# A change to a kernel

A Trainium2 kernel in Tile for eight cores. Each change is traced through the code before it is run; then its result is given, and at the end why.

## The inputs

From the reference program:

~~~python
kernel_name = 'mk_decoder_postln_d1_seqx_r4_f4fd8a'
~~~

The reference program's inputs, by name, type and shape, before any split over the cores:

~~~text
x: bfloat16 [4, 512, 512]
fside_BxS2xS2_0: bfloat16 [4, 512, 512]
ctx_1024: bfloat16 [4, 512, 256]
L0_attn_Wqkv: bfloat16 [512, 1536]
L0_attn_bqkv: bfloat16 [1536]
L0_attn_Wo: bfloat16 [512, 512]
L0_attn_bo: bfloat16 [512]
L0_ffn_gate_w: bfloat16 [16, 512]
L0_ffn_expert_bias: bfloat16 [16]
L0_ffn_w1: bfloat16 [16, 512, 352]
L0_ffn_w2: bfloat16 [16, 352, 512]
L0_ffn_w3: bfloat16 [16, 512, 352]
L0_ffn_sw1: bfloat16 [512, 704]
L0_ffn_sw2: bfloat16 [704, 512]
L0_ffn_sw3: bfloat16 [512, 704]
~~~

## The kernel

This version passes the check below.

~~~python
import numpy as np
import concourse.bass as bass
from concourse import mybir
from concourse.dve_ops import TENSOR_MUL_SAT
from concourse.masks import make_identity
BF = mybir.dt.bfloat16
F32 = mybir.dt.float32
F16 = mybir.dt.float16
OP = mybir.AluOpType
AF = mybir.ActivationFunctionType
AX = mybir.AxisListType
MAGIC = 1536.0
EPS_Q = 1e-6
FMAX = 3.4028234e38
GROUPS = [list(range(8))]
def input_shard_spec():
    b = ("core_a", "core_b")
    return {"x": (b, None, None), "fside_BxS2xS2_0": (b, None, None), "ctx_1024": (b, None, None)}
class K:
    def __init__(self, tc, ins, outs):
        self.tc, self.nc, self.ins, self.out = tc, tc.nc, ins, outs[0]
        self.n = 0
    def ps(self, shape, dt=F32, tag="ps", bufs=None):
        self.n += 1
        kw = {} if bufs is None else {"bufs": bufs}
        return self.psum.tile(shape, dt, tag=tag, name=f"ps{self.n}", **kw)
    def t(self, shape, dt, name, bufs=None, tag=None):
        self.n += 1
        kw = {} if bufs is None else {"bufs": bufs}
        return self.pool.tile(shape, dt, name=f"{name}_{self.n}", tag=tag or f"{name}_{self.n}", **kw)
    def copy(self, out, in_, eng):
        if eng == "v":
            self.nc.vector.tensor_copy(out, in_)
        else:
            self.nc.scalar.activation(out, in_, AF.Copy)
    def ag(self, o, i):
        tc = self.tc
        with tc.collective(replica_groups=GROUPS, shared_outs=[o], sems=1) as cc:
            (recv,) = cc.sems
            inc = cc.remote_dma_broadcast_einops(o, i, remote_sem=recv, repeat="R p f -> S p R f")
            cc.wait_inc(recv, 16, acquire=[o])
def kernel(tc, ins, outs):
    nc = tc.nc
    k = K(tc, ins, outs)
    V, S, G, T = nc.vector, nc.scalar, nc.gpsimd, nc.tensor
    out = outs[0]
    import ml_dtypes
    pp = np.arange(128)[:, None]
    ii = np.arange(128)[None, :]
    hm01 = np.zeros((2, 128, 2, 128), np.float32)
    hmneg = np.zeros((2, 128, 2, 128), np.float32)
    for h in range(2):
        own, oth = pp <= ii, pp <= ii + h - 1
        hm01[h] = np.stack([own, oth], 1)
        hmneg[h] = np.where(np.stack([own.T, oth.T], 1), 0.0, -30000.0)
    hm = np.stack([hm01, hmneg], 1).astype(ml_dtypes.bfloat16)
    mask_d = nc.inline_tensor(hm, name="cmask")
    cst_b = np.concatenate([np.broadcast_to(np.arange(256)[None], (128, 256)), (pp < ii)], 1)
    cstb_d = nc.inline_tensor(cst_b.astype(ml_dtypes.bfloat16), name="cstb")
    cst_f = np.concatenate([pp + 128 * np.arange(8)[None], np.broadcast_to(-2.4e-7 * np.arange(16)[None], (128, 16))], 1)
    cstf_d = nc.inline_tensor(cst_f.astype(np.float32), name="cstf")
    pid = nc.sync.partition_id()
    par = pid % 2
    order = tc.manual_schedule(engines={mybir.EngineType.PE, mybir.EngineType.SP})
    with order, tc.sbuf_pool(name="sb", bufs=1) as pool:
        k.pool = pool
        psA = tc.psum_pool(name="psA", bufs=2)
        k.psum = psA.__enter__()
        ps2 = lambda shape, dt=F32: k.ps(shape, dt, "s2", 3)
        t, ps = k.t, k.ps
        xk = t([128, 4, 512], BF, "xk", tag="xk")
        xv = ins["x"].rearrange("b (t p two) d -> (b two) p t d", two=2, p=128)
        nc.sync.dma_start(out=xk[:, 0:2, :], in_=xv[bass.ds(par, 1)].rearrange("o p t d -> p (o t) d"))
        nc.sync.dma_start(out=xk[:, 2:4, :], in_=xv[bass.ds(1 - par, 1)].rearrange("o p t d -> p (o t) d"))
        xo = xk[:, 0:2, :]
        wqkv = t([128, 4, 1536], BF, "wqkv", tag="T16")
        wq_v = ins["L0_attn_Wqkv"][:].rearrange("(c p) n -> p c n", p=128)
        for c in range(3):
            nc.sync.dma_start(out=wqkv[:, :, 512 * c : 512 * c + 512], in_=wq_v[:, :, 512 * c : 512 * c + 512])
        b12 = t([12, 128], BF, "b12")
        nc.scalar.dma_start(out=b12[:], in_=ins["L0_attn_bqkv"][:].rearrange("(c p) -> c p", p=128))
        bv = t([1, 512], BF, "bv")
        nc.scalar.dma_start(out=bv[:], in_=ins["L0_attn_bqkv"][1024:1536].rearrange("(o n) -> o n", o=1))
        bo = t([1, 512], BF, "bo")
        nc.scalar.dma_start(out=bo[:], in_=ins["L0_attn_bo"][:].rearrange("(o n) -> o n", o=1))
        mask = t([128, 2, 2, 128], BF, "mask")
        nc.sync.dma_start(out=mask[:], in_=mask_d[bass.ds(par, 1)].rearrange("o m p a n -> p (o m) a n"))
        wo = t([128, 4, 512], BF, "wo", tag="T4d")
        nc.sync.dma_start(out=wo[:], in_=ins["L0_attn_Wo"][:].rearrange("(c p) n -> p c n", p=128))
        w1q = t([128, 4, 512], BF, "w1q", tag="w1q")
        nc.sync.dma_start(out=w1q[:], in_=ins["fside_BxS2xS2_0"][0].rearrange("(c p) n -> p c n", p=128))
        w2q = t([128, 4, 256], BF, "w2q")
        nc.sync.dma_start(out=w2q[:], in_=ins["ctx_1024"][0].rearrange("(c p) n -> p c n", p=128))
        pair0 = nc.vector.partition_id() // 2 * 2
        gw = t([16, 512], BF, "gw")
        nc.scalar.dma_start(out=gw[:], in_=ins["L0_ffn_gate_w"][:])
        cstb = t([128, 384], BF, "cstb")
        nc.scalar.dma_start(out=cstb[:], in_=cstb_d[:])
        cstf = t([128, 24], F32, "cstf")
        nc.scalar.dma_start(out=cstf[:], in_=cstf_d[:])
        iota, triu, slotid = cstb[:, 0:256], cstb[:, 256:384], cstf[:, 0:8]
        eb = t([1, 16], BF, "eb")
        nc.scalar.dma_start(out=eb[:], in_=ins["L0_ffn_expert_bias"][:].rearrange("(o n) -> o n", o=1))
        SW1 = t([128, 4, 704], BF, "SW1")
        SW3 = t([128, 4, 704], BF, "SW3")
        SW2 = t([128, 6, 512], BF, "SW2")
        nc.sync.dma_start(out=SW1[:], in_=ins["L0_ffn_sw1"][:].rearrange("(c p) n -> p c n", p=128))
        nc.sync.dma_start(out=SW3[:], in_=ins["L0_ffn_sw3"][:].rearrange("(c p) n -> p c n", p=128))
        nc.sync.dma_start(out=SW2[:, 0:5, :], in_=ins["L0_ffn_sw2"][0:640, :].rearrange("(c p) n -> p c n", p=128))
        nc.sync.dma_start(out=SW2[0:64, 5, :], in_=ins["L0_ffn_sw2"][640:704, :])
        W1, W3 = {}, {}
        W2 = t([128, 8, 3, 512], BF, "W2", tag="W2")
        G.memset(W2[0:32, :, 2, :], 0.0)
        def load_w13(e, gate=None):
            W1[e] = t([128, 4, 352], BF, "W1", bufs=12, tag="W1")
            W3[e] = t([128, 4, 352], BF, "W3", bufs=12, tag="W3")
            if gate is not None:
                V.tensor_copy(W1[e][0:1, 0, 0:1], gate)
            nc.sync.dma_start(out=W1[e][:], in_=ins["L0_ffn_w1"][e].rearrange("(c p) i -> p c i", p=128))
            nc.sync.dma_start(out=W3[e][:], in_=ins["L0_ffn_w3"][e].rearrange("(c p) i -> p c i", p=128))
        def load_w2(e):
            nc.sync.dma_start(out=W2[:, e % 8, 0:2, :], in_=ins["L0_ffn_w2"][e][0:256, :].rearrange("(c p) d -> p c d", p=128))
            nc.sync.dma_start(out=W2[32:128, e % 8, 2, :], in_=ins["L0_ffn_w2"][e][256:352, :])
        def load_group(g, gate=None):
            for e in range(4 * g, 4 * g + 4):
                load_w13(e, gate if e == 4 * g else None)
                if g < 2:
                    load_w2(e)
        load_group(0)
        idb = t([128, 128], BF, "idb")
        make_identity(nc, idb[:])
        idf = t([128, 128], F32, "idf")
        make_identity(nc, idf[:])
        idh = t([128, 128], F16, "idh")
        make_identity(nc, idh[:])
        onesr = t([1, 128], BF, "onesr")
        V.memset(onesr[:], 1.0)
        onesf = t([128, 128], F32, "onesf")
        V.memset(onesf[:], 1.0)
        onesb = t([128, 128], BF, "onesb")
        G.memset(onesb[:], 1.0)
        zer = t([128, 128], BF, "zer")
        G.memset(zer[:], 0.0)
        epsln = t([128, 1], F32, "epsln")
        V.memset(epsln[:], 1e-5)
        dmy = t([1, 8], F32, "dmy")
        def act_table(i, func, after):
            S.activation(dmy[0:1, i : i + 1], after, func, scale=0.0)
        magic = t([128, 1], F32, "magic")
        V.memset(magic[:], MAGIC)
        wz = t([128, 512], BF, "wz", tag="wr")
        V.memset(wz[:], 0.0)
        def warm(n, rhs=None, lhsT=None, bank=None):
            if n == 0:
                return
            rhs = wz[:] if rhs is None else rhs
            p_ = k.ps([128, 512], F32, "wm", 1) if bank is None else bank
            for _ in range(n):
                T.matmul(p_[:, 0 : rhs.free_size()], lhsT=idb[:] if lhsT is None else lhsT, rhs=rhs, start=True, stop=True)
        warm(9, lhsT=wz[:, 0:128], bank=ps([128, 512]))
        bT = t([128, 12], F32, "bT")
        p_ = ps([128, 12], BF)
        T.transpose(p_[:], b12[:], idb[0:12, 0:12])
        V.tensor_copy(bT[:], p_[:])
        xT = t([128, 4, 512], BF, "xT", tag="T4b")
        for jj in range(2):
            for c2 in range(2):
                p_ = ps([128, 2, 2, 128], BF)
                for ci in range(2):
                    for j in range(2):
                        c = 2 * c2 + ci
                        T.transpose(p_[:, ci, j, :], xk[:, 2 * jj + j, 128 * c : 128 * c + 128], idb[:])
                k.copy(xT[:, 2 * c2 : 2 * c2 + 2, 256 * jj : 256 * jj + 256], p_[:].rearrange("p c j n -> p c (j n)"), "v" if c2 else "s")
        qT = t([128, 4, 256], BF, "qT", tag="hq0")
        kT = t([128, 4, 512], BF, "kT", tag="T4c")
        va = t([128, 4, 16, 33], BF, "va", tag="T7")
        V.memset(va[:, :, :, 32:33], 1.0)
        sc_q = 1.0 / float(np.sqrt(32.0))
        def qk_proj(c):
            p_ = ps([128, 256])
            for d in range(4):
                T.matmul(p_[:], lhsT=wqkv[:, d, 128 * c : 128 * c + 128], rhs=xT[:, d, 0:256], start=d == 0, stop=d == 3)
            V.tensor_scalar(qT[:, c, :], p_[:], bT[:, c : c + 1], sc_q, OP.add, OP.mult)
            p_ = ps([128, 512])
            for d in range(4):
                T.matmul(p_[:], lhsT=wqkv[:, d, 512 + 128 * c : 512 + 128 * c + 128], rhs=xT[:, d, :], start=d == 0, stop=d == 3)
            if c % 2:
                V.tensor_scalar(kT[:, c, :], p_[:], bT[:, 4 + c : 5 + c], None, OP.add)
            else:
                S.activation(kT[:, c, :], p_[:], AF.Identity, bias=bT[:, 4 + c : 5 + c])
        def v_proj(j):
            p_ = ps([128, 512])
            for d in range(4):
                T.matmul(p_[:], lhsT=xT[:, d, 128 * j : 128 * j + 128], rhs=wqkv[:, d, 1024:1536], start=d == 0, stop=False)
            T.matmul(p_[:], lhsT=onesr[:], rhs=bv[:], start=False, stop=True)
            V.tensor_copy(va[:, j, :, 0:32], p_[:].rearrange("p (h n) -> p h n", h=16))
        ao = t([128, 2, 16, 32], BF, "ao", tag="ao")
        rl = t([128, 2, 16], F32, "rl")
        m01 = mask[:, 0]
        pts = {}
        def scores(c, cc):
            for rp in range(2):
                s_ = ps2([128, 2, 512])
                for ri in range(2):
                    r = 32 * (2 * rp + ri)
                    for a in range(2):
                        T.matmul(s_[:, ri, 256 * a : 256 * a + 256], lhsT=kT[r : r + 32, c, 256 * a : 256 * a + 128], rhs=qT[r : r + 32, c, :], start=True, stop=True)
                pt = t([128, 2, 2, 2, 128], BF, "pt1", bufs=3 if c == 2 else 4, tag="y" if c == 2 else "pt1")
                S.activation(pt[:].rearrange("p r a b n -> p r (a b n)"), s_[:], AF.Exp)
                V.tensor_tensor(pt[:, :, :, 0, :], pt[:, :, :, 0, :], m01.unsqueeze(1).to_broadcast([128, 2, 2, 128]), OP.mult)
                pts[(c, rp)] = pt
        def late(cp):
            for rp in range(2):
                s_ = ps2([128, 2, 2, 2, 128])
                for ri in range(2):
                    r = 32 * (2 * rp + ri)
                    for ci in range(2):
                        for a in range(2):
                            c = 2 * cp + ci
                            T.matmul(s_[:, ri, ci, a, :], lhsT=kT[r : r + 32, c, 256 * a + 128 : 256 * a + 256], rhs=qT[r : r + 32, c, 128:256], start=True, stop=True)
                pt = t([128, 2, 2, 2, 128], BF, "pt2", bufs=3, tag="pt2")
                S.activation(pt[:].rearrange("p r c a n -> p (r c a n)"), s_[:].rearrange("p r c a n -> p (r c a n)"), AF.Exp)
                v = pt[:].rearrange("p r c a n -> p (r c) a n")
                V.tensor_tensor(v, v, m01.unsqueeze(1).to_broadcast([128, 4, 2, 128]), OP.mult)
                pts[("l", cp, rp)] = pt
        def av(cp, fill=0):
            for tt in range(2):
                if fill:
                    warm(fill, bank=ps([128, 512]))
                o_ = ps([128, 8, 33])
                for hh in range(8):
                    ci, rr = hh // 4, hh % 4
                    h = 8 * cp + hh
                    p1, p2 = pts[(2 * cp + ci, rr // 2)], pts[("l", cp, rr // 2)]
                    blocks = [(p1[:, rr % 2, a, tt, :], va[:, 2 * a, h, :]) for a in range(2)]
                    if tt:
                        blocks += [(p2[:, rr % 2, ci, a, :], va[:, 2 * a + 1, h, :]) for a in range(2)]
                    for i, (l_, r_) in enumerate(blocks):
                        T.matmul(o_[:, hh, :], lhsT=l_, rhs=r_, start=i == 0, stop=i == len(blocks) - 1)
                rv_ = rl[:, tt, 8 * cp : 8 * cp + 8]
                V.reciprocal(rv_, o_[:, :, 32])
                V.tensor_tensor(ao[:, tt, 8 * cp : 8 * cp + 8, :], o_[:, :, 0:32], rv_.unsqueeze(2).to_broadcast([128, 8, 32]), OP.mult)
        qk_proj(0)
        qk_proj(1)
        scores(0, 0)
        scores(1, 0)
        v_proj(0)
        v_proj(2)
        late(0)
        v_proj(1)
        v_proj(3)
        qk_proj(2)
        scores(2, 1)
        qk_proj(3)
        scores(3, 1)
        av(0)
        wmx = [t([128, 512], BF, "wmxa", tag="xqT"), t([128, 256], BF, "wmxb")]
        wab = t([128, 4, 512], BF, "wab", tag="T4b")
        U16 = mybir.dt.uint16
        for i, (w_, n) in enumerate(((w1q, 512), (w2q, 256))):
            V.tensor_scalar(wab[:, :, 0:n].bitcast(U16), w_[:].bitcast(U16), 0x7FFF, None, OP.bitwise_and)
            V.tensor_tensor(wab[:, 0:2, 0:n], wab[:, 0:2, 0:n], wab[:, 2:4, 0:n], OP.max)
            V.tensor_tensor(wmx[i][:], wab[:, 0, 0:n], wab[:, 1, 0:n], OP.max)
        late(1)
        aoT = t([128, 4, 256], BF, "aoT", tag="aoT")
        def ao_flip(c2):
            p_ = ps([128, 2, 2, 128], BF)
            for ci in range(2):
                for j in range(2):
                    T.transpose(p_[:, ci, j, :], ao[:, j].rearrange("p h n -> p (h n)")[:, 128 * (2 * c2 + ci) : 128 * (2 * c2 + ci) + 128], idb[:])
            k.copy(aoT[:, 2 * c2 : 2 * c2 + 2, :], p_[:].rearrange("p c j n -> p c (j n)"), "v")
        ao_flip(0)
        av(1, 3)
        warm(3, bank=ps([128, 512]))
        def attention_true_max():
            for tt in range(2):
                nj = 2 * (tt + 1)
                for h in range(16):
                    c, r = h // 4, 32 * (h % 4)
                    s_ = ps([128, nj, 128])
                    n = 0
                    for jb in range(tt + 1):
                        for a in range(2):
                            T.matmul(s_[:, n, :], lhsT=qT[r : r + 32, c, 128 * tt : 128 * tt + 128], rhs=kT[r : r + 32, c, 256 * a + 128 * jb : 256 * a + 128 * jb + 128], start=True, stop=True)
                            n += 1
                    sm = t([128, 4, 128], F32, "sm", bufs=4, tag="pt1")
                    if tt:
                        V.tensor_copy(sm[:, 0:2, :], s_[:, 0:2, :])
                    V.tensor_tensor(sm[:, nj - 2 : nj, :], s_[:, nj - 2 : nj, :], mask[:, 1], OP.add)
                    nm = t([128, 1], F32, "nm", bufs=2, tag="nm")
                    V.tensor_reduce(nm[:], sm[:, 0:nj, :], AX.XY, OP.max, negate=True)
                    pe = t([128, 4, 128], BF, "pe", bufs=4, tag="pt1")
                    S.activation(pe[:, 0:nj, :], sm[:, 0:nj, :], AF.Exp, bias=nm[:])
                    pt_ = ps([128, 4, 128], BF)
                    for j in range(nj):
                        T.transpose(pt_[:, j, :], pe[:, j, :], idb[:])
                    pt = t([128, 4, 128], BF, "ptf", bufs=3, tag="pt2")
                    V.tensor_copy(pt[:, 0:nj, :], pt_[:, 0:nj, :])
                    o_ = ps([128, 33])
                    for j in range(nj):
                        T.matmul(o_[:], lhsT=pt[:, j, :], rhs=va[:, 2 * (j % 2) + j // 2, h, :], start=j == 0, stop=j == nj - 1)
                    rs = t([128, 1], F32, "rs", bufs=2, tag="rs")
                    V.reciprocal(rs[:], o_[:, 32:33])
                    V.tensor_scalar(ao[:, tt, h, :], o_[:, 0:32], rs[:], None, OP.mult)
        psA.__exit__(None, None, None)
        psB = tc.psum_pool(name="psB", bufs=7)
        k.psum = psB.__enter__()
        flag = t([1, 1], mybir.dt.int32, "flag")
        act_table(0, AF.Sqrt, pts[("l", 1, 1)][0:1, 0, 0, 0, 0:1])
        def layernorm(src, dst, tagn):
            for i in range(2):
                st = t([128, 6], F32, "lnst", bufs=2, tag="lnst")
                mv = t([128, 2], F32, "lnmv", bufs=2, tag="lnmv")
                sd = t([128, 1], F32, "lnsd", bufs=2, tag="lnsd")
                rstd = t([128, 1], F32, "lnr", bufs=2, tag="lnr")
                V.bn_stats(st[:], src[i])
                V.bn_aggr(mv[:], st[:])
                S.activation(sd[:], mv[:, 1:2], AF.Sqrt, bias=epsln[:])
                V.reciprocal(rstd[:], sd[:])
                if i == 0:
                    nmr = t([128, 1], F32, "lnm", bufs=2, tag="lnm")
                    V.scalar_tensor_tensor(nmr[:], mv[:, 0:1], -1.0, rstd[:], OP.mult, OP.mult)
                    S.activation(dst[i], src[i], AF.Identity, bias=nmr[:], scale=rstd[:])
                else:
                    V.tensor_scalar(dst[i], src[i], mv[:, 0:1], rstd[:], OP.subtract, OP.mult)
        def amax_tok(src, nch, dst, cols):
            for i in range(2):
                p_ = ps([128, nch, 128])
                for c in range(nch):
                    T.transpose(p_[:, c, :], src[i][:, 128 * c : 128 * c + 128], idf[:])
                V.tensor_reduce(cols[:, i, :], p_[:], AX.X, OP.max, apply_absolute_value=True)
            V.tensor_tensor(dst, cols[:, 0, :], cols[:, 1, :], OP.max)
        cols1 = t([128, 2, 4], F32, "cols1")
        x1 = t([128, 2, 512], F32, "x1", tag="x1")
        send1 = t([128, 4], F32, "send1")
        def post_attn(mid=lambda: None):
            pp_ = [ps([128, 512]) for _ in range(2)]
            st = t([128, 2, 6], F32, "pst", bufs=2, tag="pst")
            mv = t([128, 2, 2], F32, "pmv", bufs=2, tag="pmv")
            sd = t([128, 2, 2], F32, "psd", bufs=2, tag="psd")
            nmr = t([128, 1], F32, "lnm", bufs=2, tag="lnm")
            for tt in range(2):
                T.matmul(pp_[tt][:], lhsT=idb[:], rhs=xo[:, tt, :], start=True, stop=False)
                T.matmul(pp_[tt][:], lhsT=onesr[:], rhs=bo[:], start=False, stop=False)
                for c in range(4):
                    T.matmul(pp_[tt][:], lhsT=aoT[:, c, 128 * tt : 128 * tt + 128], rhs=wo[:, c, :], start=False, stop=c == 3)
                V.bn_stats(st[:, tt, :], pp_[tt][:])
                V.bn_aggr(mv[:, tt, :], st[:, tt, :])
                S.activation(sd[:, tt, 0:1], mv[:, tt, 1:2], AF.Sqrt, bias=epsln[:])
                if tt == 0:
                    V.reciprocal(sd[:, 0, 1:2], sd[:, 0, 0:1])
                    V.scalar_tensor_tensor(nmr[:], mv[:, 0, 0:1], -1.0, sd[:, 0, 1:2], OP.mult, OP.mult)
                    S.activation(x1[:, 0, :], pp_[0][:], AF.Identity, bias=nmr[:], scale=sd[:, 0, 1:2])
                    mid()
            V.reciprocal(sd[:, 1, 1:2], sd[:, 1, 0:1])
            V.tensor_scalar(x1[:, 1, :], pp_[1][:], mv[:, 1, 0:1], sd[:, 1, 1:2], OP.subtract, OP.mult)
            amax_tok([x1[:, 0, :], x1[:, 1, :]], 4, send1[:], cols1)
        rwi = t([128, 6], F32, "rwi")
        def w_max(i, lo, hi):
            p_ = ps([128, hi - lo, 128], BF)
            for c in range(hi - lo):
                T.transpose(p_[:, c, :], wmx[i][:, 128 * c : 128 * c + 128], idb[:])
            V.tensor_reduce(rwi[:, lo:hi], p_[:], AX.X, OP.max, apply_absolute_value=True)
        def early():
            ok = t([128, 32], F32, "ok")
            okc = t([128, 1], F32, "okc")
            rlf = rl[:].rearrange("p a h -> p (a h)")
            V.tensor_scalar(ok[:], rlf, 1e20, None, OP.is_lt)
            V.scalar_tensor_tensor(ok[:], rlf, 1e-30, ok[:], OP.is_gt, OP.mult)
            V.tensor_reduce(okc[:], ok[:], AX.X, OP.add)
            okc_.append(okc)
        def mid():
            w_max(0, 0, 4)
            okp = ps([1, 1])
            T.matmul(okp[:], lhsT=okc_[0][:], rhs=onesf[:, 0:1], start=True, stop=True)
            V.tensor_scalar(flag[:], okp[:], 4095.5, None, OP.is_lt)
        okc_ = []
        with tc.manual_schedule(engines={mybir.EngineType.DVE, mybir.EngineType.Activation}):
            ao_flip(1)
            early()
            post_attn(mid)
        rw1, rw2 = rwi[:, 0:4], rwi[:, 4:6]
        def w_inv(lo, hi):
            V.tensor_scalar(rwi[:, lo:hi], rwi[:, lo:hi], EPS_Q, None, OP.max)
            V.reciprocal(rwi[:, lo:hi], rwi[:, lo:hi])
        w_inv(0, 4)
        bad = nc.values_load(flag[0:1, 0:1], engines=[mybir.EngineType.PE, mybir.EngineType.DVE, mybir.EngineType.Activation, mybir.EngineType.Pool, mybir.EngineType.SP], min_val=0, max_val=1)
        with tc.If(bad > 0, preferred_fallthrough_block=False):
            attention_true_max()
            ao_flip(0)
            ao_flip(1)
            post_attn()
            warm(10, bank=ps([128, 512]))
        def bcast_row(col, n, eng, tagn="dg"):
            p_ = ps([128, n, 128])
            dg = t([128, 4, 128], F32, tagn, bufs=1, tag=tagn)
            for c in range(0, n, 2):
                if eng is V:
                    V.tensor_tensor(dg[:, c : c + 2, :], idf[:].unsqueeze(1).to_broadcast([128, 2, 128]), col[:, c : c + 2].unsqueeze(2).to_broadcast([128, 2, 128]), OP.mult)
                else:
                    for i in range(c, c + 2):
                        S.activation(dg[:, i, :], idf[:], AF.Copy, scale=col[:, i : i + 1])
                T.matmul(p_[:, c : c + 2, :], lhsT=onesf[:], rhs=dg[:, c : c + 2, :], start=True, stop=True)
            return p_[:].rearrange("p a b -> p (a b)")
        def smooth_quant(xs_in, wq, rw, nd, tagn, send, gate_group, post=None):
            nch = nd // 128
            allm = t([128, 8, nch], F32, f"allm{tagn}")
            k.ag(allm[:], send[:])
            ax = t([128, nch], F32, f"ax{tagn}")
            V.tensor_tensor(ax[:], allm[:, bass.ds(pair0, 1), :].rearrange("p o c -> p (o c)"), allm[:, bass.ds(pair0 + 1, 1), :].rearrange("p o c -> p (o c)"), OP.max)
            raw = t([128, nch], F32, f"raw{tagn}")
            V.scalar_tensor_tensor(raw[:], ax[:], EPS_Q, rw, OP.max, OP.mult)
            sv = t([128, nch], F32, f"sv{tagn}")
            S.activation(sv[:], raw[:], AF.Sqrt)
            V.tensor_scalar(sv[:], sv[:], EPS_Q, None, OP.max)
            rv = t([128, nch], F32, f"rv{tagn}")
            V.reciprocal(rv[:], sv[:])
            s_row = bcast_row(sv, nch, V)
            r_row = bcast_row(rv, nch, S, "dg2")
            load_group(gate_group, allm[0:1, 0, 0:1])
            rrow = t([128, nd], F32, "rrow", tag="wr")
            S.activation(rrow[:], r_row, AF.Copy)
            scales = t([128, 6], F32, f"scl{tagn}")
            invs = t([128, 6], F32, f"inv{tagn}")
            mxs = t([128, 6], F32, f"mxs{tagn}")
            xqT = t([128, nch, 2, 128], BF, f"xqT{tagn}", tag="xqT")
            wqT = t([128, nch, 4, 128], BF, f"wqT{tagn}", tag="xk")
            ys, qs = {}, {}
            def scaled(i):
                if i < 4:
                    ys[i] = t([128, nd], F32, "y", bufs=3, tag="y")
                    V.tensor_tensor(ys[i][:], wq[:, i, :], s_row, OP.mult)
                else:
                    ys[i] = t([128, nd], F32, "yx", tag=f"hq{i - 4}")
                    G.tensor_tensor(ys[i][:], xs_in[i - 4], rrow[:], OP.mult)
            def row_max(i):
                c = slice(i, i + 1)
                V.tensor_reduce(mxs[:, c], ys[i][:], AX.X, OP.max, apply_absolute_value=True)
                V.tensor_scalar(scales[:, c], mxs[:, c], EPS_Q, 1.0 / 127.0, OP.max, OP.mult)
                V.reciprocal(invs[:, c], scales[:, c])
            def quant(i, nwarm):
                q = t([128, nd], F16, "q", bufs=3, tag="q")
                S.activation(q[:], ys[i][:], AF.Identity, bias=magic[:], scale=invs[:, i : i + 1])
                p_ = ps([128, nch, 128], F16)
                for c in range(nch):
                    T.transpose(p_[:, c, :], q[:, 128 * c : 128 * c + 128], idh[:])
                qs[i] = p_
                warm(nwarm, q[:], idh[:])
            def unmagic(i, eng):
                dst = wqT[:, :, i, :] if i < 4 else xqT[:, :, i - 4, :]
                if eng is S:
                    S.activation(dst, qs[i][:], AF.Copy, bias=-MAGIC)
                else:
                    V.tensor_scalar(dst, qs[i][:], -MAGIC, None, OP.add)
            dgw = t([128, 4, 128], F32, "dgw", tag="dg")
            wrow = []
            def w_diag(i):
                G.tensor_scalar(dgw[:, i, :], idf[:], scales[:, i : i + 1], None, OP.mult)
            def w_bcast(i):
                if not wrow:
                    wrow.append(ps([128, 4, 128]))
                T.matmul(wrow[0][:, i : i + 2, :], lhsT=onesf[:], rhs=dgw[:, i : i + 2, :], start=True, stop=True)
            scaled(4)
            scaled(5)
            scaled(0)
            row_max(0)
            quant(0, 2)
            w_diag(0)
            scaled(1)
            row_max(1)
            quant(1, 2)
            w_diag(1)
            unmagic(0, S)
            scaled(2)
            row_max(2)
            quant(2, 2)
            w_diag(2)
            unmagic(1, V)
            scaled(3)
            row_max(3)
            quant(3, 1)
            w_diag(3)
            unmagic(2, S)
            row_max(4)
            quant(4, 0)
            row_max(5)
            w_bcast(0)
            quant(5, 0)
            w_bcast(2)
            unmagic(3, V)
            unmagic(4, S)
            unmagic(5, V)
            wr = t([128, 512], F32, "wr", tag="wr")
            S.activation(wr[:], wrow[0][:].rearrange("p a b -> p (a b)"), AF.Copy)
            if tagn == "1":
                act_table(1, AF.Silu, wr[0:1, 0:1])
            hs = []
            for i in range(2):
                p_ = ps([128, 512])
                for c in range(nch):
                    T.matmul(p_[:], lhsT=xqT[:, c, i, :], rhs=wqT[:, c].rearrange("p a b -> p (a b)"), start=c == 0, stop=c == nch - 1)
                h_ = t([128, 512], F32, f"hq{i}", tag=f"hq{i}")
                V.scalar_tensor_tensor(h_[:], p_[:], scales[:, 4 + i : 5 + i], wr[:], OP.mult, OP.mult)
                hs.append(h_)
                if post is not None:
                    post(i, h_)
            return hs
        order2 = tc.manual_schedule(engines={mybir.EngineType.DVE, mybir.EngineType.Activation})
        order2.__enter__()
        h1 = smooth_quant([x1[:, 0, :], x1[:, 1, :]], w1q, rw1, 512, "1", send1, 1)
        a = t([128, 2, 256], F32, "a", tag="aoT")
        for i in range(2):
            sg = t([128, 256], F32, "sg", bufs=2, tag="sg")
            S.activation(sg[:], h1[i][:, 0:256], AF.Silu)
            V.tensor_tensor(a[:, i, :], sg[:], h1[i][:, 256:512], OP.mult)
        act_table(2, AF.Sqrt, sg[0:1, 0:1])
        send2 = t([128, 2], F32, "send2")
        cols2 = t([128, 2, 2], F32, "cols2")
        amax_tok([a[:, 0, :], a[:, 1, :]], 2, send2[:], cols2)
        w_max(1, 4, 6)
        w_inv(4, 6)
        gwT = t([128, 4, 16], BF, "gwT")
        p_ = ps([128, 4, 16], BF)
        for c in range(4):
            T.transpose(p_[:, c, :], gw[:, 128 * c : 128 * c + 128], idb[0:16, 0:16])
        V.tensor_copy(gwT[:], p_[:])
        ebr = t([128, 16], F32, "ebr")
        p_ = ps([128, 16])
        T.matmul(p_[:], lhsT=onesr[:], rhs=eb[:], start=True, stop=True)
        V.tensor_tensor(ebr[:], p_[:], cstf[:, 8:24], OP.add)
        x2p = t([128, 2, 512], F32, "x2p", tag="T4b")
        x2 = t([128, 2, 512], F32, "x2", tag="T4d")
        x2T = t([128, 4, 256], BF, "x2T", tag="w1q")
        x2L = t([128, 4, 256], BF, "x2L", tag="T4c")
        gm = t([128, 2, 8], F32, "gm")
        V.memset(gm[:], -1e30)
        offB = t([128, 17], F32, "offB")
        V.memset(offB[:, 16:17], 1e9)
        ln2 = {}
        def flip(src, dst, j, eng):
            p_ = ps([128, 4, 128], BF)
            for c in range(4):
                T.transpose(p_[:, c, :], src[:, j, 128 * c : 128 * c + 128], idb[:])
            k.copy(dst[:, :, 128 * j : 128 * j + 128], p_[:], eng)
        def post2(i, h_):
            if i == 1:
                ln2["xh"] = xh = t([128, 2, 512], BF, "xh", tag="hq0")
                mv, sd, rstd = ln2[0]
                V.reciprocal(rstd[:], sd[:])
                nmr = t([128, 1], F32, "lnm", bufs=2, tag="lnm")
                V.scalar_tensor_tensor(nmr[:], mv[:, 0:1], -1.0, rstd[:], OP.mult, OP.mult)
                S.activation(x2[:, 0, :], x2p[:, 0, :], AF.Identity, bias=nmr[:], scale=rstd[:])
                S.activation(xh[:, 0, :], x2[:, 0, :], AF.Copy)
            st = t([128, 6], F32, "lnst", bufs=2, tag="lnst")
            mv = t([128, 2], F32, "lnmv", bufs=2, tag="lnmv")
            sd = t([128, 1], F32, "lnsd", bufs=2, tag="lnsd")
            rstd = t([128, 1], F32, "lnr", bufs=2, tag="lnr")
            V.tensor_tensor(x2p[:, i, :], h_[:], x1[:, i, :], OP.add)
            V.bn_stats(st[:], x2p[:, i, :])
            V.bn_aggr(mv[:], st[:])
            S.activation(sd[:], mv[:, 1:2], AF.Sqrt, bias=epsln[:])
            ln2[i] = (mv, sd, rstd)
            if i == 1:
                ln2["xl"] = xl = t([128, 2, 512], BF, "xl", tag="hq1")
                V.tensor_tensor(xl[:, 0, :], x2[:, 0, :], xh[:, 0, :], OP.subtract)
                V.reciprocal(rstd[:], sd[:])
                V.tensor_scalar(x2[:, 1, :], x2p[:, 1, :], mv[:, 0:1], rstd[:], OP.subtract, OP.mult)
                S.activation(xh[:, 1, :], x2[:, 1, :], AF.Copy)
                act_table(3, AF.Sigmoid, xh[0:1, 1, 0:1])
        smooth_quant([a[:, 0, :], a[:, 1, :]], w2q, rw2, 256, "2", send2, 2, post2)
        xh, xl = ln2["xh"], ln2["xl"]
        flip(xh, x2T, 0, "v")
        flip(xl, x2L, 0, "v")
        V.tensor_tensor(xl[:, 1, :], x2[:, 1, :], xh[:, 1, :], OP.subtract)
        flip(xh, x2T, 1, "v")
        flip(xl, x2L, 1, "v")
        lg = ps([128, 2, 16])
        for j in range(2):
            for n, src in enumerate((x2T, x2L)):
                for c in range(4):
                    T.matmul(lg[:, j, :], lhsT=src[:, c, 128 * j : 128 * j + 128], rhs=gwT[:, c, :], start=n == 0 and c == 0, stop=n == 1 and c == 3)
        sc = t([128, 2, 16], F32, "sc")
        S.activation(sc[:], lg[:], AF.Sigmoid)
        act_table(4, AF.Silu, sc[0:1, 0, 0:1])
        scb = t([128, 2, 16], F32, "scb")
        V.tensor_tensor(scb[:], sc[:], ebr[:].unsqueeze(1).to_broadcast([128, 2, 16]), OP.add)
        V.tensor_reduce(gm[:, :, 0:4], scb[:].rearrange("p t (g e) -> p t g e", g=4), AX.X, OP.max)
        top = t([128, 2, 8], F32, "top")
        gsel = t([128, 2, 4], F32, "gsel")
        msk = t([128, 2, 16], F32, "msk")
        top4 = t([128, 2, 8], F32, "top4")
        for j in range(2):
            V.max(top[:, j, :], gm[:, j, :])
            V.tensor_scalar(gsel[:, j, :], gm[:, j, 0:4], top[:, j, 1:2], 1.0, OP.is_ge, OP.subtract)
        V.scalar_tensor_tensor(
            msk[:].rearrange("p t (g e) -> p (t g) e", g=4),
            gsel[:].rearrange("p t g -> p (t g)").unsqueeze(2).to_broadcast([128, 8, 4]),
            1e30,
            scb[:].rearrange("p t (g e) -> p (t g) e", g=4),
            OP.mult,
            OP.add,
        )
        selb = t([128, 2, 32], BF, "selb")
        nsel = t([128, 2, 16], F32, "nsel")
        for j in range(2):
            V.max(top4[:, j, :], msk[:, j, :])
            V.tensor_scalar(selb[:, j, 0:16], msk[:, j, :], top4[:, j, 3:4], None, OP.is_ge)
        ci = t([128, 2, 16], F32, "ci")
        for j in range(2):
            V.tensor_tensor_scan(ci[:, j, :], onesf[:, 0:16], selb[:, j, 0:16], 0.0, OP.mult, OP.add)
        V.tensor_tensor(selb[:, :, 16:32], ci[:], selb[:, :, 0:16], OP.subtract)
        V.tensor_scalar(nsel[:], selb[:, :, 0:16], -1000.0, 1000.0, OP.mult, OP.add)
        U = [ps([128, 2, 256]) for _ in range(3)] + [k.ps([128, 2, 256], F32, "wm", 1)]
        Y = [ps([128, 2, 256]) for _ in range(2)]
        flat = lambda b: b[:].rearrange("p a b -> p (a b)")
        nu = [0]
        def next_u():
            nu[0] += 1
            return U[(nu[0] - 1) % 4]
        def up_shared(c):
            n = 128 if c < 5 else 64
            u = next_u()
            for m, w in ((0, SW1), (1, SW3)):
                for d in range(4):
                    T.matmul(u[0:n, m, :], lhsT=w[:, d, 128 * c : 128 * c + n], rhs=x2T[:, d, :], start=d == 0, stop=d == 3)
            h_ = t([128, 256], BF, "hc", bufs=3, tag="pt2")
            sg = t([128, 256], BF, "sgc", bufs=3, tag="q")
            S.activation(sg[0:n], u[0:n, 0, :], AF.Silu)
            return h_[0:n], u[0:n, 1, :], sg[0:n], c
        def mul_shared(h_, u, sg, c):
            V.tensor_tensor(h_, u, sg, OP.mult)
        def down_shared(h_, u, sg, c):
            n = 128 if c < 5 else 64
            for j in range(2):
                T.matmul(flat(Y[j]), lhsT=h_[:, 128 * j : 128 * j + 128], rhs=SW2[0:n, c, :], start=c == 0, stop=c == 5)
        sh = [up_shared(0), up_shared(1)]
        mul_shared(*sh[0])
        cp = ps([128, 64])
        T.matmul(cp[:, 0:16], lhsT=triu, rhs=selb[:, 0, 0:16], start=True, stop=True)
        T.matmul(cp[:, 16:32], lhsT=onesb[:], rhs=selb[:, 0, 0:16], start=True, stop=False)
        T.matmul(cp[:, 16:32], lhsT=triu, rhs=selb[:, 1, 0:16], start=False, stop=True)
        for j in range(2):
            T.matmul(cp[:, 32:64], lhsT=onesb[:], rhs=selb[:, j, :], start=j == 0, stop=j == 1)
        I32 = mybir.dt.int32
        offi = t([1, 16], I32, "offi")
        cnti = t([1, 16], I32, "cnti")
        rk = t([128, 2, 16], F32, "rk")
        V.tensor_scalar(offi[:], cp[0:1, 48:64], 1024.0, None, OP.min)
        V.tensor_tensor(rk[:], cp[:, 0:32].rearrange("p (j e) -> p j e", j=2), nsel[:], OP.add)
        ET = mybir.EngineType
        why = "clamped when it is computed"
        _, offs = nc.values_load_multi_w_load_instructions(offi[0:1, 1:16], engines=[ET.DVE, ET.Activation, ET.Pool], min_val=0, max_val=1024, skip_runtime_bounds_check_because=why)
        win = lambda e: slice(0, 256) if e == 0 else bass.ds(offs[e - 1], 256)
        V.tensor_scalar(cnti[:], cp[0:1, 32:48], 1.0, 256.0, OP.max, OP.min)
        V.tensor_copy(offB[:, 0:16], cp[:, 48:64])
        P = [t([128, 1280], BF, "P0", tag="T4c"), t([128, 1280], BF, "P1", tag="xk")]
        todo = list(range(16))
        def build_P(n):
            for _ in range(min(n, len(todo))):
                e = todo.pop(0)
                for j in range(2):
                    V.tensor_scalar(P[j][:, win(e)], iota, rk[:, j, e : e + 1], None, OP.is_equal)
        build_P(2)
        mul_shared(*sh[1])
        for c in range(2, 6):
            down_shared(*sh[c - 2])
            sh.append(up_shared(c))
            build_P(4)
            mul_shared(*sh[c])
        _, cnts = nc.values_load_multi_w_load_instructions(cnti[0:1, :], engines=[ET.PE, ET.DVE], min_val=1, max_val=256, skip_runtime_bounds_check_because=why)
        sr = [T.shape_register(e) for e in range(16)]
        sv = [V.shape_register(e) for e in range(16)]
        for e in range(0, 16, 4):
            T.move_shape(sr[e : e + 4], [[(1, cnts[e + i])] for i in range(4)])
        for c in (4, 5):
            down_shared(*sh[c])
        zb = t([128, 2, 512], BF, "zb", tag="aoT")
        for j in range(2):
            S.activation(zb[:, j, :], flat(Y[j]), AF.Copy)
        xg = t([128, 4, 1280], BF, "xg", tag="T16")
        G.memset(xg[:, :, 1024:1280], 0.0)
        xge = {0: xg[:, :, 0:256]}
        yT = [t([128, 2, 1280], BF, "yTa", tag="T4b"), t([128, 2, 1280], BF, "yTb", tag="T4d")]
        wslot = t([128, 8], F32, "wslot")
        PT = t([128, 8, 256], BF, "PT", tag="x1")
        def gather(half, d):
            u = next_u()
            for j in range(2):
                T.matmul(flat(u), lhsT=xh[:, j, 128 * d : 128 * d + 128], rhs=P[j][:, 512 * half : 512 * half + 512], start=j == 0, stop=j == 1)
            k.copy(xg[:, d, 512 * half : 512 * half + 512], flat(u), "v" if d % 2 else "s")
        def slot_weights():
            sel = t([128, 2, 16], F32, "sel")
            V.tensor_tensor(sel[:], selb[:, :, 0:16], sc[:], OP.mult)
            wsum = t([128, 2], F32, "wsum")
            V.tensor_reduce(wsum[:], sel[:], AX.X, OP.add)
            V.reciprocal(wsum[:], wsum[:])
            cwb = t([128, 2, 16], BF, "cwb")
            V.tensor_tensor(cwb[:], sel[:], wsum[:].unsqueeze(2).to_broadcast([128, 2, 16]), OP.mult)
            wp = ps([128, 8, 16])
            for s in range(8):
                for j in range(2):
                    T.matmul(wp[:, s, :], lhsT=P[j][:, 128 * s : 128 * s + 128], rhs=cwb[:, j, :], start=j == 0, stop=j == 1)
            ge = t([128, 8, 17], F32, "ge")
            V.tensor_tensor(ge[:], slotid.unsqueeze(2).to_broadcast([128, 8, 17]), offB[:].unsqueeze(1).to_broadcast([128, 8, 17]), OP.is_ge)
            V.tensor_tensor(ge[:, :, 0:16], ge[:, :, 0:16], ge[:, :, 1:17], OP.subtract)
            V.tensor_tensor(ge[:, :, 0:16], ge[:, :, 0:16], wp[:], OP.mult)
            V.tensor_reduce(wslot[:], ge[:, :, 0:16], AX.X, OP.add)
        def flip_P(s0):
            p_ = ps([128, 4, 256], BF)
            for s in range(4):
                for j in range(2):
                    T.transpose(p_[:, s, 128 * j : 128 * j + 128], P[j][:, 128 * (s0 + s) : 128 * (s0 + s) + 128], idb[:])
            k.copy(PT[:, s0 : s0 + 4, :], p_[:], "v")
        def fetch(e):
            if 0 < e < 16:
                x_ = t([128, 4, 256], BF, "xge", bufs=3, tag="y")
                (V if e < 3 else G).tensor_copy(x_[:], xg[:, :, win(e)])
                xge[e] = x_[:]
        def up(e, c, h_):
            u = next_u()
            lo = (0, 128, 224)[c]
            for m, w in ((0, W1[e]), (1, W3[e])):
                for d in range(4):
                    T.matmul(u[:, m, :].shape_from_register(sr[e]), lhsT=w[:, d, lo : lo + 128], rhs=xge[e][:, d, :].shape_from_register(sr[e]), start=d == 0, stop=d == 3)
            sg = t([128, 256], BF, "sgc", bufs=3, tag="q")
            S.activation(sg[:], u[:, 0, :], AF.Silu)
            V.custom_op(TENSOR_MUL_SAT, out=h_[:, c, :].shape_from_register(sv[e]), in0=u[:, 1, :].shape_from_register(sv[e]), in1=sg[:].shape_from_register(sv[e]), s0=FMAX, s1=-FMAX)
        def down(e, c, h_):
            for d in range(4):
                T.matmul(Y[2 * (e % 2) + d // 2][:, d % 2, :].shape_from_register(sr[e]), lhsT=W2[:, e % 8, c, 128 * d : 128 * d + 128], rhs=h_[:, c, :].shape_from_register(sr[e]), start=c == 0 and d % 2 == 0, stop=c == 2 and d % 2 == 1)
            if c < 2:
                return
            for i in range(2):
                k.copy(yT[i][:, :, win(e)], Y[2 * (e % 2) + i][:], "v" if i or e % 4 == 3 else "s")
            if e < 8:
                load_w2(e + 8)
            if e < 4:
                load_w13(e + 12)
        pend = []
        def step(e, c, h_):
            up(e, c, h_)
            pend.append((e, c, h_))
            if len(pend) > 3:
                down(*pend.pop(0))
        he = lambda: t([128, 3, 256], BF, "he", bufs=3, tag="pt2")
        for d in range(4):
            gather(0, d)
        for e in range(0, 16, 4):
            V.move_shape(sv[e : e + 4], [[(1, cnts[e + i])] for i in range(4)])
        h_ = he()
        step(0, 0, h_)
        gather(1, 0)
        gather(1, 1)
        step(0, 1, h_)
        gather(1, 2)
        gather(1, 3)
        step(0, 2, h_)
        fetch(1)
        flip_P(0)
        fetch(2)
        flip_P(4)
        slot_weights()
        Y += [ps([128, 2, 256]) for _ in range(2)]
        for b in (2, 3):
            T.matmul(flat(Y[b]), lhsT=zer[:], rhs=xh[:, 0, :], start=True, stop=True)
        fetch(3)
        for e in range(1, 16):
            h_ = he()
            for c in range(3):
                step(e, c, h_)
            fetch(e + 3)
        yps = [flat(U[0]), flat(U[1])]
        for j in range(2):
            for n, src in enumerate((xh, xl, zb)):
                T.matmul(yps[j], lhsT=idb[:], rhs=src[:, j, :], start=n == 0, stop=False)
        while pend:
            down(*pend.pop(0))
        warm(4, xh[:, 0, :], idb[:], flat(U[2]))
        U[2:] = []
        Y.clear()
        def combine(s, yb):
            for j in range(2):
                T.matmul(yps[j], lhsT=PT[:, s, 128 * j : 128 * j + 128], rhs=yb, start=False, stop=s == 7)
        for s in range(8):
            p_ = ps([128, 4, 128], BF)
            for d in range(4):
                T.transpose(p_[:, d, :], yT[d // 2][:, d % 2, 128 * s : 128 * s + 128], idb[:])
            if s % 2 == 0:
                yb = t([128, 2, 512], BF, "yb", bufs=4, tag="pt1")
            dst, src = yb[:, s % 2, :], p_[:].rearrange("p c n -> p (c n)")
            if s in (1, 3, 5):
                S.activation(dst, src, AF.Copy, scale=wslot[:, s : s + 1])
            else:
                V.tensor_scalar(dst, src, wslot[:, s : s + 1], None, OP.mult)
            if s == 5:
                act_table(5, AF.Sqrt, dst[0:1, 0:1])
            pend.append((s, dst))
            if len(pend) > 2:
                combine(*pend.pop(0))
        while pend:
            combine(*pend.pop(0))
        xf = t([128, 2, 512], BF, "xf", tag="ao")
        layernorm(yps, [xf[:, 0, :], xf[:, 1, :]], "3")
        order2.__exit__(None, None, None)
        ya = t([128, 8, 1024], BF, "ya", tag="W2")
        k.ag(ya[:], xf[:].rearrange("p t d -> p (t d)"))
        ov = out.rearrange("b (t p two) d -> b two p t d", two=2, p=128)
        for r in range(8):
            [nc.sync, nc.scalar][r % 2].dma_start(out=ov[r // 2][r % 2], in_=ya[:, r, :].rearrange("p (t d) -> p t d", t=2))
        psB.__exit__(None, None, None)
~~~

## The check

Each version is built for the chip and then run in the instruction-level simulator with its race detector on. The run must end, and the outputs must be finite and agree with the reference within bounds. A version can fail by a data race, a semaphore race, a deadlock, NaN or inf, wrong values, a read of memory that it has not written, or a refusal by the build. The simulator fills memory that was never written with NaN and refuses most reads of bytes that still belong to an earlier tile. Tile gives a tile its slot at its first write; tiles of one tag take their slots in the order in which the code first writes them, while other ready work may be reordered; a deadlock over slots is found when the kernel is built. The race detector takes semaphore waits and drains, with what follows from them, as order. Queue order serves between TensorE's matmuls and transposes, except in the row-tile case below; on another engine it does not order a compute instruction's write after an earlier compute instruction's read, whatever the distance. It also counts as data races, when nothing orders them, two engines on one PSUM bank and 32-partition quadrant, reads included; two matmuls from different row tiles of one tiling mode into one bank and quadrant; and two Pool instructions in which different Q7 cores both read or both write the same 16 partitions, the cores being counted from each operand's start partition. A wait on an engine's compute instruction covers its earlier compute instructions. Most reads of SBUF or PSUM bytes last written under another tensor's name are refused, padding included.

## Change 1, to the kernel above

~~~diff
--- before.py
+++ after.py
@@ -2,6 +2,8 @@
 import concourse.bass as bass
 from concourse import mybir
 from concourse.dve_ops import TENSOR_MUL_SAT
+from concourse.kernels.custom_comms.operand import get_peer_info
+from concourse.libnrt import PhysicalAddress, logical_to_physical_core_id
 from concourse.masks import make_identity
 BF = mybir.dt.bfloat16
 F32 = mybir.dt.float32
@@ -799,12 +801,26 @@
                 combine(*pend.pop(0))
         while pend:
             combine(*pend.pop(0))
-        xf = t([128, 2, 512], BF, "xf", tag="ao")
-        layernorm(yps, [xf[:, 0, :], xf[:, 1, :]], "3")
+        xf = [t([128, 512], BF, f"xf{h}", tag=f"hq{h}") for h in range(2)]
+        layernorm(yps, [xf[0][:], xf[1][:]], "3")
         order2.__exit__(None, None, None)
-        ya = t([128, 8, 1024], BF, "ya", tag="W2")
-        k.ag(ya[:], xf[:].rearrange("p t d -> p (t d)"))
+        ya = [t([128, 8, 512], BF, "ya0", tag="T16"), t([128, 8, 512], BF, "ya1", tag="W2")]
+        with tc.collective(replica_groups=GROUPS, shared_outs=[ya[0][:], ya[1][:]], sems=2) as cc:
+            for arm in tc.SwitchCoreId([mybir.EngineType.Pool], n=256):
+                rank, node = arm.logical % 8, arm.node_id_4
+                at = lambda r: PhysicalAddress.from_phys(logical_to_physical_core_id(arm.logical - rank + r, node), node_id=node)
+                if rank:
+                    peer = get_peer_info(arm.pa, at(0))
+                    for h in range(2):
+                        cc.remote_dma(ya[h][:, rank, :], xf[h][:], remote_sem=cc.sems[h], pid=peer.peer_pid, routing_id=peer.peer_routing_id, dma_engine_mask=peer.peer_dma_mask)
+                else:
+                    cc.wait_entry_barrier(synchronizes=[ya[0][:], ya[1][:]])
+                    inc = sum(get_peer_info(at(r), arm.pa).peer_dma_mask.bit_count() for r in range(1, 8))
+                    for h in range(2):
+                        cc.wait_inc(cc.sems[h], inc, acquire=[ya[h][:]])
         ov = out.rearrange("b (t p two) d -> b two p t d", two=2, p=128)
-        for r in range(8):
-            [nc.sync, nc.scalar][r % 2].dma_start(out=ov[r // 2][r % 2], in_=ya[:, r, :].rearrange("p (t d) -> p t d", t=2))
+        with tc.If(pid == 0):
+            for h in range(2):
+                for r in range(8):
+                    nc.sync.dma_start(out=ov[r // 2][r % 2][:, h, :], in_=xf[h][:] if r == 0 else ya[h][:, r, :])
         psB.__exit__(None, None, None)
~~~

### Trace

1. The diff, in order.
 - Imports: `get_peer_info`, `PhysicalAddress`, `logical_to_physical_core_id`.
 - `xf` becomes two tiles [128, 512] BF, tags `hq0` and `hq1` in place of `ao`.
 - `layernorm` writes `xf[0][:]` and `xf[1][:]`.
 - `ya` becomes two tiles [128, 8, 512] BF, tags `T16` and `W2`.
 - `k.ag` is replaced by a collective with two semaphores, in which ranks 1 to 7 send to rank 0 from Pool.
 - The output DMAs go under `tc.If(pid == 0)`, all on SP, sixteen in place of eight, reading `xf` for r = 0.

2. Slot sizes. `hq0` holds `qT` (4·256·2 = 2048 bytes), F32 tiles of 512 (2048) and `xh` (2·512·2 = 2048). `xf[0]` is 1024 bytes. `hq1` has the same slot size, with F32 tiles of 512 and `xl`. `T16` holds `wqkv` (4·1536·2 = 12288) and `xg` (4·1280·2 = 10240); `ya0` needs 8·512·2 = 8192. `W2` holds 8·3·512·2 = 24576; `ya1` needs 8192. No tag grows, so space is not a question.

3. Can `xf[0]` overwrite `xh` while it is still needed? Readers of `xh`: `flip`, `gather`, the zeroing matmul of `Y[2]` and `Y[3]`, the identity matmuls into `yps`, and `warm(4, xh[:, 0, :], idb[:], flat(U[2]))`. `xl` ends in the identity matmuls. All are traced before `layernorm(yps, ...)`, and no later line names `xh` or `xl`. With bufs=1 the release depends on all accessors, and PE needs nothing from `xf`, so no cycle of slots arises. The order of first writes on `hq0` is `qT`, `yx`, `hq0`, `yx`, `hq0`, `xh`, `xf0`, which is code order.

4. Can `ya0` land on a live `xg`? The last reads of `xg` are `fetch(15)` through `G.tensor_copy` and, for expert 0, the matmuls on `xge[0]`. Fifteen is the last useful trip, since `if 0 < e < 16` drops 16 to 18. These precede the `down` calls, `combine` and `layernorm`. The local release is tracked. A remote writer needs more: rank 3 may finish while rank 0 is still running experts. The line that answers is `shared_outs=[ya[0][:], ya[1][:]]`. The old `k.ag` sent with only `shared_outs` and a send call, so the collective itself supplies the readiness of the receiver to a sender. Whether `cc.remote_dma` waits in the same way is not printed; the explicit barrier on the arm that sends nothing agrees with sends that carry it.

5. Addresses and shapes of the send. For rank 1, h = 0: source `xf[0][:]` [128, 512], destination `ya[0][:, 1, :]` [128, 512]. Rank 4, h = 1: `ya[1][:, 4, :]`. Rank 7: `ya[h][:, 7, :]`. Rows are distinct, so no two senders write the same bytes. The slot address is the same on each core because one program is built. Row 0 is written by nobody.

6. Counts. Each semaphore `cc.sems[h]` gets one DMA from each of seven peers, limited to `dma_engine_mask=peer.peer_dma_mask` of `get_peer_info(arm.pa, at(0))`. Rank 0 sums `get_peer_info(at(r), arm.pa).peer_dma_mask.bit_count()` for r = 1 to 7: source first, destination second, as on the sending side. The Trainium skill's DMA page says each participating engine's last descriptor posts +1 after that engine's data. With a mask of m engines the increment is then m per peer, and the sum is the full count. The 16 in the passing `ag` is a count for a broadcast from all eight ranks, a different split of engines, so it does not contradict this.

7. Can a wait be met by a mix of increments? The two halves have separate semaphores, and the wait is for the total from all seven peers; a partial set cannot reach it. The same page warns about two in-flight DMAs sharing one semaphore where a smaller count is awaited; here only the full sum is awaited. Ranks 1 to 7 receive no data, and their arms hold no `cc.wait_inc`. Nobody waits for a ninth sender, so no hang shows.

8. Arm arithmetic. For logical 0: rank 0, `at(r)` is logical r. For logical 11: rank 3, `at(0)` is logical 8. The group is eight consecutive cores, matching `GROUPS`. `pid == 0` must be the same core as rank 0, which holds when the group starts at a multiple of eight.

9. Engine legality. The switch names Pool only, and the sends run from SBUF. `pid` comes from `nc.sync.partition_id()`, so its value belongs to SP; the old loop also used `nc.scalar`, and the new one uses only `nc.sync`, so the conditional needs SP alone. No DMA touches PSUM. The collective is also after `order2.__exit__`.

10. Reads under the If. r = 0 reads `xf[h]`, written locally by ACT (h = 0) and DVE (h = 1). r = 1 reads `ya[h][:, 1, :]`, covered by `acquire=[ya[h][:]]`; r = 4 and r = 7 likewise. Row 0 of `ya`, the unwritten one, is skipped by `if r == 0`. Reads are tracked against the acquire on Pool.

11. Output map. `ov` is [b, two, p, t, d]; `ov[r // 2][r % 2][:, h, :]` is [128, 512]. r = 7, h = 1 gives batch 3, parity 1, t = 1. The former write split `ya[:, r, :]` as (t d) with t = 2, so h equals t. All 16 blocks are covered once on core 0.

12. Do cores 1 to 7 owe an output? Formerly every core wrote all of `out`; now only core 0 does. If each core's copy were compared, seven would hold unwritten memory. No printed line says which copies are read; nothing in the code shards the output, and a full result exists on core 0.

13. Weighing. Slots, rows, counts and output indices close. The riskiest new access is the remote write into `ya[h][:, rank, :]` on rank 0, closed by `shared_outs` with the entry barrier, and on the reading side by `cc.wait_inc(cc.sems[h], inc, acquire=[ya[h][:]])`. The remaining doubt is the unwritten output on the other cores, which would show as NaN. A pass is the more likely forecast.

Verdict before the run: it passes the check (chance of passing: 66 in 100).

### Result

The version passed the check.

## Why change 1 passed

A near version read memory that it had not written, or went out of bounds:

~~~text
concourse.bass_interp.WorkerFailure: Worker process crashed during simulation: 2 (exit code 1), 3 (exit code 1), 4 (exit code 1), 5 (exit code 1), 6 (exit code 1), 8 (exit code 1)
Worker 2 raised RuntimeError: Attempt to read data for sbuf tensor ya0_679_3183 (id: 476) accessed memory that's potentially conflicting with
- xg_555_2156 (line 32, id: 365)
(The other workers' errors are in this exception's `raised`, and on stderr.)
~~~

From that version to this one:

~~~diff
--- before.py
+++ after.py
@@ -820,6 +820,7 @@
                         cc.wait_inc(cc.sems[h], inc, acquire=[ya[h][:]])
         ov = out.rearrange("b (t p two) d -> b two p t d", two=2, p=128)
-        for h in range(2):
-            for r in range(8):
-                [nc.sync, nc.scalar][r % 2].dma_start(out=ov[r // 2][r % 2][:, h, :], in_=xf[h][:] if r == 0 else ya[h][:, r, :])
+        with tc.If(pid == 0):
+            for h in range(2):
+                for r in range(8):
+                    nc.sync.dma_start(out=ov[r // 2][r % 2][:, h, :], in_=xf[h][:] if r == 0 else ya[h][:, r, :])
         psB.__exit__(None, None, None)
~~~

The place most likely to break was the output stage on the seven cores that only send. In the `SwitchCoreId` arms, `ya[h][:, rank, :]` is filled on rank 0 alone; every other core's own `ya[0]` and `ya[1]` get no bytes. Their SBUF there still holds what the slots of tags `T16` and `W2` held before.

The near version let all cores run the sixteen output DMAs. Worker 2 was refused reading `ya0` because the bytes still belonged to `xg`, the previous tile on `T16`. Workers 3, 4, 5, 6 and 8 also crashed; their texts are not printed, and the same cause is likely. `with tc.If(pid == 0):` keeps those reads on the one core that receives.

There, `cc.wait_inc(cc.sems[h], inc, acquire=[ya[h][:]])` holds no engine itself, but later reads of `ya[h]` wait for its count; after the join they wait for the largest over the arms, which is rank 0's `inc`. Row 0, which no peer sends, is replaced by `xf[h][:] if r == 0`. The rule comes from the check's text and the message: most reads of SBUF or PSUM bytes last written under another tensor's name are refused. The pass also shows that core 0's output sufficed for the comparison.

On a chip. No chip run of this version is shown, and a pass in the simulator leaves that open.

The trace in hindsight. The forecast was right. Step 10 decided it, with step 8: guarded reads, row 0 skipped, rows 1 to 7 acquired; but it never said what the guard prevents on the other cores. Step 3's tag order is right, but its list of readers of `xh` leaves out the subtractions into `xl` and `act_table(3, AF.Sigmoid, xh[0:1, 1, 0:1])`; both come before `layernorm`, so its conclusion stands. Step 6's "a broadcast from all eight ranks, a different split of engines" is loose: the 16 is 2 from each of eight senders. Step 4 left the wait of `cc.remote_dma` unprinted and rested on a guess. Its "These precede the `down` calls" is false for most experts: `fetch(15)` is traced after `down` for experts 0 to 11, though still before `combine` and `layernorm`. Step 10's "the acquire on Pool" is false: `cc.wait_inc` as written holds no engine, and the output reads of `ya[h]` on SP wait for the count themselves. The pass settles the doubt of step 12.

To carry over. When an all-gather becomes a gather to one core, check that every later read of the receive buffer runs only on that core, and that the row no peer sends is read from elsewhere.
